# First layer moved to split float32r matmuls with on-chip operand preparation, an exactness test and a conditional fp32 recomputation

A Trainium2 kernel in raw Bass, reviewed for correctness before it was run.

## The reference

~~~python
import numpy as np
import jax
import jax.numpy as jnp
def _softmax(x, axis=-1):
    return jax.nn.softmax(x, axis=axis)
def _gelu(x):
    return jax.nn.gelu(x, approximate=True)
def _silu(x):
    return jax.nn.silu(x)
def _sigmoid(x):
    return jax.nn.sigmoid(x)
def _layernorm(x, axis=-1, eps=1e-05):
    m = jnp.mean(x, axis=axis, keepdims=True)
    v = jnp.var(x, axis=axis, keepdims=True)
    return (x - m) / jnp.sqrt(v + eps)
def _scatter_add(tgt, idx, src, axis=0):
    return tgt.at[idx].add(src)
def _segment_sum(src, seg, n):
    return jax.ops.segment_sum(src, seg, n)
kernel_name = 'mk_rec_standalone_d1_rec_r8_47feda'
def setup_inputs(seed: int=0):
    np.random.seed(seed)
    _w = jnp.asarray
    def _rec_inputs():
        import jax
        import jax.numpy as jnp
        _rk = jax.random.key(seed)
        r_x = jax.random.bernoulli(jax.random.fold_in(_rk, 1), 0.0003262, (512, 12288)).astype(jnp.float32)
        return r_x
    r_x = _rec_inputs()
    def _L0_rec_setup():
        import jax, jax.numpy as jnp
        import numpy as np
        B = 256
        IN_DIM = 12288
        H1 = 256
        H2 = 32
        key = jax.random.key(seed)
        ks = jax.random.split(key, 7)
        x = (jax.random.uniform(ks[0], (B, IN_DIM), dtype=jnp.float32) < 32.0 / IN_DIM).astype(jnp.float32)
        s1 = 1.0 / np.sqrt(IN_DIM)
        s2 = 1.0 / np.sqrt(H1)
        s3 = 1.0 / np.sqrt(H2)
        return {'x': x, 'W1': jax.random.normal(ks[1], (H1, IN_DIM), dtype=jnp.float32) * s1, 'b1': jax.random.normal(ks[2], (H1,), dtype=jnp.float32) * s1, 'W2': jax.random.normal(ks[3], (H2, H1), dtype=jnp.float32) * s2, 'b2': jax.random.normal(ks[4], (H2,), dtype=jnp.float32) * s2, 'Wout': jax.random.normal(ks[5], (1, H2), dtype=jnp.float32) * s3, 'bout': jax.random.normal(ks[6], (1,), dtype=jnp.float32) * s3}
    _L0_rec_all = _L0_rec_setup()
    _L0_rec_in = {k: v for k, v in _L0_rec_all.items() if k in ('W1', 'b1', 'W2', 'b2', 'Wout', 'bout')}
    del _L0_rec_all
    return {'r_x': r_x, 'L0_rec_W1': _L0_rec_in['W1'], 'L0_rec_b1': _L0_rec_in['b1'], 'L0_rec_W2': _L0_rec_in['W2'], 'L0_rec_b2': _L0_rec_in['b2'], 'L0_rec_Wout': _L0_rec_in['Wout'], 'L0_rec_bout': _L0_rec_in['bout']}
def reference(r_x, L0_rec_W1, L0_rec_b1, L0_rec_W2, L0_rec_b2, L0_rec_Wout, L0_rec_bout):
    import jax
    import jax.numpy as jnp
    def _L0_rec_ref(x, W1, b1, W2, b2, Wout, bout):
        import jax, jax.numpy as jnp
        import numpy as np
        B = 256
        IN_DIM = 12288
        H1 = 256
        H2 = 32
        h1 = jax.nn.relu(jnp.dot(x, W1.T) + b1)
        h2 = jax.nn.relu(jnp.dot(h1, W2.T) + b2)
        out = jnp.dot(h2, Wout.T) + bout
        return out
    y = _L0_rec_ref(r_x, L0_rec_W1, L0_rec_b1, L0_rec_W2, L0_rec_b2, L0_rec_Wout, L0_rec_bout)
    return y
_drawn_inputs = setup_inputs
def setup_inputs(seed=0):
    import zlib
    import numpy as np
    out = dict(_drawn_inputs(seed))
    spreads = {}
    factors = {'L0_rec_b1': 4.287}
    for name, (base, spread) in spreads.items():
        noise = np.random.default_rng([zlib.crc32(name.encode()), seed]).standard_normal(out[name].shape)
        drawn = base * np.exp(spread * noise) if base else spread * noise
        out[name] = jnp.asarray(drawn.astype(out[name].dtype))
    for name, factor in factors.items():
        out[name] = (out[name] * factor).astype(out[name].dtype)
    return out
~~~

## The kernel before

This version passed the check below.

~~~python
from contextlib import ExitStack
import concourse.bass as bass
from concourse import mybir
P = 128
NB = 512
T = 4
RING = 4
F32 = mybir.dt.float32
ACT = mybir.ActivationFunctionType
ALU = mybir.AluOpType
def bass_three_layer_mlp(nc: bass.Bass, x, w1, b1, w2, b2, wout, bout, out):
    chunks = x.shape[0]
    h1_halves = w1.shape[2] // T // P
    h2_dim = w2.shape[2]
    H1 = h1_halves * P
    rounds = chunks // RING
    with ExitStack() as ctx:
        def sb(name, shape, dt=F32):
            return ctx.enter_context(nc.sbuf_tensor(name, shape, dt))
        def psum(name, shape):
            return ctx.enter_context(nc.psum_tensor(name, shape, F32))
        def sem(name):
            return ctx.enter_context(nc.semaphore(name))
        x_raw = sb("x_raw", [P, RING, T * NB])
        w_raw = sb("w_raw", [P, RING, T * H1])
        zeros = sb("zeros", [P, NB])
        b1_sb = sb("b1_sb", [P, h1_halves])
        w2_sb = sb("w2_sb", [P, h1_halves, h2_dim])
        b2_sb = sb("b2_sb", [h2_dim, 1])
        wout_sb = sb("wout_sb", [h2_dim, 1])
        bout_sb = sb("bout_sb", [1, 1])
        h1 = sb("h1", [P, h1_halves, NB])
        h2 = sb("h2", [h2_dim, NB])
        y = sb("y", [1, NB])
        h1_ps = psum("h1_ps", [P, h1_halves, NB])
        h2_ps = psum("h2_ps", [h2_dim, NB])
        y_ps = psum("y_ps", [1, NB])
        x_landed = [sem(f"x_landed{s}") for s in range(RING)]
        w_landed = [sem(f"w_landed{s}") for s in range(RING)]
        small_landed = sem("small_landed")
        zeros_set = sem("zeros_set")
        chunk_used = sem("chunk_used")
        h1_summed = sem("h1_summed")
        h1_ready = sem("h1_ready")
        h2_summed = sem("h2_summed")
        h2_ready = sem("h2_ready")
        y_summed = sem("y_summed")
        y_ready = sem("y_ready")
        out_stored = sem("out_stored")
        block = ctx.enter_context(nc.Block())
        @block.sync
        def _(sp):
            def load(c, s):
                sp.dma_start(w_raw[:, s, :], w1[c]).then_inc(w_landed[s], 16)
                sp.dma_start(x_raw[:, s, :], x[c]).then_inc(x_landed[s], 16)
            for s in range(RING):
                load(s, s)
            for dst, src in ((b1_sb, b1), (w2_sb, w2), (b2_sb, b2), (wout_sb, wout), (bout_sb, bout)):
                sp.dma_start(dst[:], src).then_inc(small_landed, 16)
            with sp.Fori(1, rounds) as r:
                for s in range(RING):
                    sp.wait_ge(chunk_used, (r - 1) * RING + s + 1)
                    load(r * RING + s, s)
            sp.wait_ge(y_ready, 1)
            sp.dma_start(out, y[:]).then_inc(out_stored, 16)
            sp.wait_ge(out_stored, 16)
        @block.tensor
        def _(pe):
            pe.wait_ge(zeros_set, 1)
            for m in range(h1_halves):
                nc.tensor.matmul(h1_ps[:, m, :], zeros[:, 0:P], zeros[:], start=True, stop=False)
            with pe.Fori(0, rounds) as r:
                for s in range(RING):
                    pe.wait_ge(w_landed[s], (r + 1) * 16)
                    pe.wait_ge(x_landed[s], (r + 1) * 16)
                    for t in range(T):
                        for m in range(h1_halves):
                            last = nc.tensor.matmul(
                                h1_ps[:, m, :], w_raw[:, s, t * H1 + m * P:t * H1 + (m + 1) * P],
                                x_raw[:, s, t * NB:(t + 1) * NB], start=False, stop=False)
                    last.then_inc(chunk_used, 1)
            for m in range(h1_halves):
                nc.tensor.matmul(h1_ps[:, m, :], zeros[:, 0:P], zeros[:], start=False, stop=True).then_inc(h1_summed, 1)
            pe.wait_ge(small_landed, 16 * 5)
            for m in range(h1_halves):
                pe.wait_ge(h1_ready, m + 1)
                last = nc.tensor.matmul(h2_ps[:], w2_sb[:, m, :], h1[:, m, :],
                                        start=(m == 0), stop=(m == h1_halves - 1))
            last.then_inc(h2_summed, 1)
            pe.wait_ge(h2_ready, 1)
            nc.tensor.matmul(y_ps[:], wout_sb[:], h2[:], start=True, stop=True).then_inc(y_summed, 1)
        @block.vector
        def _(dve):
            nc.vector.memset(zeros[:], 0.0).then_inc(zeros_set, 1)
        @block.scalar
        def _(act):
            act.wait_ge(small_landed, 16 * 5)
            for m in range(h1_halves):
                act.wait_ge(h1_summed, m + 1)
                nc.scalar.activation(h1[:, m, :], h1_ps[:, m, :], ACT.Relu,
                                     bias=b1_sb[:, m:m + 1]).then_inc(h1_ready, 1)
            act.wait_ge(h2_summed, 1)
            nc.scalar.activation(h2[:], h2_ps[:], ACT.Relu, bias=b2_sb[:]).then_inc(h2_ready, 1)
            act.wait_ge(y_summed, 1)
            nc.scalar.activation(y[:], y_ps[:], ACT.Identity, bias=bout_sb[:]).then_inc(y_ready, 1)
def kernel(r_x, L0_rec_W1, L0_rec_b1, L0_rec_W2, L0_rec_b2, L0_rec_Wout, L0_rec_bout):
    import numpy as np
    import concourse.bacc as bacc
    from concourse.bass_utils import run_bass_kernel_spmd as run
    def chunked(a):
        rows, K = a.shape
        return np.ascontiguousarray(a.reshape(rows, K // (P * T), P, T).transpose(1, 2, 3, 0)).reshape(
            K // (P * T), P, T * rows)
    def halves(a):
        rows, H1 = a.shape
        return np.ascontiguousarray(a.reshape(rows, H1 // P, P).transpose(2, 1, 0))
    r_x, W1, b1, W2, b2, Wout, bout = (
        np.asarray(a) for a in (r_x, L0_rec_W1, L0_rec_b1, L0_rec_W2, L0_rec_b2, L0_rec_Wout, L0_rec_bout))
    arrays = {
        "x": chunked(r_x),
        "w1": chunked(W1),
        "b1": np.ascontiguousarray(b1.reshape(-1, P).T),
        "w2": halves(W2),
        "b2": b2.reshape(-1, 1),
        "wout": np.ascontiguousarray(Wout.T),
        "bout": bout.reshape(1, 1),
    }
    nc = bacc.Bacc("TRN2", target_bir_lowering=False, num_devices=1)
    args = [nc.dram_tensor(n, a.shape, mybir.dt.from_np(a.dtype), kind="ExternalInput").ap() for n, a in arrays.items()]
    out = nc.dram_tensor("out", (1, r_x.shape[0]), F32, kind="ExternalOutput").ap()
    bass_three_layer_mlp(nc, *args, out)
    r = run(nc, [arrays], core_ids=[0])
    return r.results[0]["out"].reshape(-1, 1)
~~~

## The change

The first layer should run on float32r operands and still give an fp32-accurate sum. W1 is split on chip into a rounded part `w_hi` and a remainder `w_lo`, and x is rounded into `x_r`, which loses nothing when x has no low mantissa bits. ScalarE sums the low 16 bits of every x word, and that sum becomes a flag. If the flag is nonzero, SP, PE and ScalarE take a branch that reloads everything, repeats the layer in plain fp32 and stores the output again.

~~~diff
--- before.py
+++ after.py
@@ -5,16 +5,22 @@
 NB = 512
 T = 4
 RING = 4
 F32 = mybir.dt.float32
+F32R = mybir.dt.float32r
+BF16 = mybir.dt.bfloat16
+U16 = mybir.dt.uint16
+I32 = mybir.dt.int32
 ACT = mybir.ActivationFunctionType
 ALU = mybir.AluOpType
+AX_X = mybir.AxisListType.X
 def bass_three_layer_mlp(nc: bass.Bass, x, w1, b1, w2, b2, wout, bout, out):
     chunks = x.shape[0]
     h1_halves = w1.shape[2] // T // P
     h2_dim = w2.shape[2]
     H1 = h1_halves * P
     rounds = chunks // RING
+    n_small = 5
     with ExitStack() as ctx:
         def sb(name, shape, dt=F32):
             return ctx.enter_context(nc.sbuf_tensor(name, shape, dt))
         def psum(name, shape):
@@ -22,9 +28,17 @@
         def sem(name):
             return ctx.enter_context(nc.semaphore(name))
         x_raw = sb("x_raw", [P, RING, T * NB])
         w_raw = sb("w_raw", [P, RING, T * H1])
-        zeros = sb("zeros", [P, NB])
+        x_r = sb("x_r", [P, RING, T * NB], F32R)
+        w_hi = sb("w_hi", [P, RING, T * H1], F32R)
+        w_lo = sb("w_lo", [P, RING, T * H1], F32R)
+        low_copy = sb("low_copy", [P, T * NB], BF16)
+        low_sums = sb("low_sums", [P, chunks])
+        low_sum = sb("low_sum", [P, 1])
+        ones = sb("ones", [P, 1])
+        inexact = sb("inexact", [1, 1])
+        zeros = sb("zeros", [P, NB], BF16)
         b1_sb = sb("b1_sb", [P, h1_halves])
         w2_sb = sb("w2_sb", [P, h1_halves, h2_dim])
         b2_sb = sb("b2_sb", [h2_dim, 1])
         wout_sb = sb("wout_sb", [h2_dim, 1])
@@ -34,76 +48,161 @@
         y = sb("y", [1, NB])
         h1_ps = psum("h1_ps", [P, h1_halves, NB])
         h2_ps = psum("h2_ps", [h2_dim, NB])
         y_ps = psum("y_ps", [1, NB])
+        inexact_ps = psum("inexact_ps", [1, 1])
         x_landed = [sem(f"x_landed{s}") for s in range(RING)]
         w_landed = [sem(f"w_landed{s}") for s in range(RING)]
         small_landed = sem("small_landed")
         zeros_set = sem("zeros_set")
-        chunk_used = sem("chunk_used")
-        h1_summed = sem("h1_summed")
-        h1_ready = sem("h1_ready")
+        ones_set = sem("ones_set")
+        x_rounded = sem("x_rounded")
+        x_checked = sem("x_checked")
+        w_hi_ready = sem("w_hi_ready")
+        w_lo_ready = sem("w_lo_ready")
+        slots_free = sem("slots_free")
+        half_summed = [sem(f"half_summed{m}") for m in range(h1_halves)]
+        h1_ready = [sem(f"h1_ready{m}") for m in range(h1_halves)]
         h2_summed = sem("h2_summed")
         h2_ready = sem("h2_ready")
         y_summed = sem("y_summed")
         y_ready = sem("y_ready")
+        low_summed = sem("low_summed")
+        inexact_summed = sem("inexact_summed")
+        inexact_ready = sem("inexact_ready")
         out_stored = sem("out_stored")
+        gx_landed = [sem(f"gx_landed{s}") for s in range(RING)]
+        gw_landed = [sem(f"gw_landed{s}") for s in range(RING)]
+        g_used = sem("g_used")
         block = ctx.enter_context(nc.Block())
+        def inexact_flag(eng):
+            eng.wait_ge(inexact_ready, 1)
+            return eng.value_load(inexact[0:1, 0:1].bitcast(I32))
         @block.sync
         def _(sp):
-            def load(c, s):
-                sp.dma_start(w_raw[:, s, :], w1[c]).then_inc(w_landed[s], 16)
-                sp.dma_start(x_raw[:, s, :], x[c]).then_inc(x_landed[s], 16)
+            def load(c, s, x_sems, w_sems):
+                sp.dma_start(w_raw[:, s, :], w1[c]).then_inc(w_sems[s], 16)
+                sp.dma_start(x_raw[:, s, :], x[c]).then_inc(x_sems[s], 16)
+            def store_y(n):
+                sp.wait_ge(y_ready, n)
+                sp.dma_start(out, y[:]).then_inc(out_stored, 16)
+                sp.wait_ge(out_stored, 16 * n)
             for s in range(RING):
-                load(s, s)
+                load(s, s, x_landed, w_landed)
             for dst, src in ((b1_sb, b1), (w2_sb, w2), (b2_sb, b2), (wout_sb, wout), (bout_sb, bout)):
                 sp.dma_start(dst[:], src).then_inc(small_landed, 16)
-            with sp.Fori(1, rounds) as r:
-                for s in range(RING):
-                    sp.wait_ge(chunk_used, (r - 1) * RING + s + 1)
-                    load(r * RING + s, s)
-            sp.wait_ge(y_ready, 1)
-            sp.dma_start(out, y[:]).then_inc(out_stored, 16)
-            sp.wait_ge(out_stored, 16)
+            with sp.Fori(0, rounds - 1) as r:
+                for s in range(RING):
+                    done = r * RING + (s + 1)
+                    sp.wait_ge(w_lo_ready, done)
+                    sp.wait_ge(x_rounded, done)
+                    sp.wait_ge(x_checked, done)
+                    load(r * RING + (s + RING), s, x_landed, w_landed)
+            store_y(1)
+            with sp.If(inexact_flag(sp) != 0):
+                for s in range(RING):
+                    load(s, s, gx_landed, gw_landed)
+                with sp.Fori(0, rounds - 1) as r:
+                    for s in range(RING):
+                        sp.wait_ge(g_used, r * RING + (s + 1))
+                        load(r * RING + (s + RING), s, gx_landed, gw_landed)
+                store_y(2)
         @block.tensor
         def _(pe):
+            def open_sums():
+                for m in range(h1_halves):
+                    last = nc.tensor.matmul(h1_ps[:, m, :], zeros[:, 0:P], zeros[:], start=True, stop=False,
+                                            skip_group_check=True)
+                return last
+            def later_layers(n):
+                for m in range(h1_halves):
+                    pe.wait_ge(h1_ready[m], n)
+                    last = nc.tensor.matmul(h2_ps[:], w2_sb[:, m, :], h1[:, m, :],
+                                            start=(m == 0), stop=(m == h1_halves - 1))
+                last.then_inc(h2_summed, 1)
+                pe.wait_ge(h2_ready, n)
+                nc.tensor.matmul(y_ps[:], wout_sb[:], h2[:], start=True, stop=True).then_inc(y_summed, 1)
             pe.wait_ge(zeros_set, 1)
-            for m in range(h1_halves):
-                nc.tensor.matmul(h1_ps[:, m, :], zeros[:, 0:P], zeros[:], start=True, stop=False)
+            open_sums().then_inc(slots_free, RING)
             with pe.Fori(0, rounds) as r:
                 for s in range(RING):
-                    pe.wait_ge(w_landed[s], (r + 1) * 16)
-                    pe.wait_ge(x_landed[s], (r + 1) * 16)
-                    for t in range(T):
+                    c = r * RING + (s + 1)
+                    pe.wait_ge(w_lo_ready, c)
+                    pe.wait_ge(x_rounded, c)
+                    for m in range(h1_halves):
+                        for t in range(T):
+                            for w in (w_hi, w_lo):
+                                last = nc.tensor.matmul(
+                                    h1_ps[:, m, :], w[:, s, t * H1 + m * P:t * H1 + (m + 1) * P],
+                                    x_r[:, s, t * NB:(t + 1) * NB], start=False, stop=False,
+                                    skip_group_check=True)
+                        last.then_inc(half_summed[m], 1)
+                        if m == h1_halves - 1:
+                            pe.wait_ge(half_summed[m], c)
+                            pe.sem_inc(slots_free, 1)
+            pe.wait_ge(small_landed, 16 * n_small)
+            later_layers(1)
+            pe.wait_ge(low_summed, 1)
+            pe.wait_ge(ones_set, 1)
+            nc.tensor.matmul(inexact_ps[:], low_sum[:], ones[:], start=True, stop=True).then_inc(inexact_summed, 1)
+            with pe.If(inexact_flag(pe) != 0):
+                open_sums()
+                with pe.Fori(0, rounds) as r:
+                    for s in range(RING):
+                        pe.wait_ge(gw_landed[s], (r + 1) * 16)
+                        pe.wait_ge(gx_landed[s], (r + 1) * 16)
                         for m in range(h1_halves):
-                            last = nc.tensor.matmul(
-                                h1_ps[:, m, :], w_raw[:, s, t * H1 + m * P:t * H1 + (m + 1) * P],
-                                x_raw[:, s, t * NB:(t + 1) * NB], start=False, stop=False)
-                    last.then_inc(chunk_used, 1)
-            for m in range(h1_halves):
-                nc.tensor.matmul(h1_ps[:, m, :], zeros[:, 0:P], zeros[:], start=False, stop=True).then_inc(h1_summed, 1)
-            pe.wait_ge(small_landed, 16 * 5)
-            for m in range(h1_halves):
-                pe.wait_ge(h1_ready, m + 1)
-                last = nc.tensor.matmul(h2_ps[:], w2_sb[:, m, :], h1[:, m, :],
-                                        start=(m == 0), stop=(m == h1_halves - 1))
-            last.then_inc(h2_summed, 1)
-            pe.wait_ge(h2_ready, 1)
-            nc.tensor.matmul(y_ps[:], wout_sb[:], h2[:], start=True, stop=True).then_inc(y_summed, 1)
+                            for t in range(T):
+                                last = nc.tensor.matmul(
+                                    h1_ps[:, m, :], w_raw[:, s, t * H1 + m * P:t * H1 + (m + 1) * P],
+                                    x_raw[:, s, t * NB:(t + 1) * NB], start=False, stop=False,
+                                    skip_group_check=True)
+                            last.then_inc(half_summed[m] if m < h1_halves - 1 else g_used, 1)
+                later_layers(2)
         @block.vector
         def _(dve):
             nc.vector.memset(zeros[:], 0.0).then_inc(zeros_set, 1)
+            nc.vector.memset(ones[:], 1.0).then_inc(ones_set, 1)
+            with dve.Fori(0, rounds) as r:
+                for s in range(RING):
+                    c = r * RING + (s + 1)
+                    dve.wait_ge(x_landed[s], (r + 1) * 16)
+                    dve.wait_ge(slots_free, c)
+                    nc.vector.tensor_copy(x_r[:, s, :], x_raw[:, s, :]).then_inc(x_rounded, 1)
+                    dve.wait_ge(w_hi_ready, c)
+                    nc.vector.tensor_tensor(w_lo[:, s, :], w_raw[:, s, :], w_hi[:, s, :].bitcast(F32),
+                                            ALU.subtract).then_inc(w_lo_ready, 1)
+            dve.wait_ge(x_checked, chunks)
+            nc.vector.tensor_reduce(low_sum[:], low_sums[:], AX_X, ALU.add).then_inc(low_summed, 1)
+            dve.wait_ge(inexact_summed, 1)
+            nc.vector.tensor_copy(inexact[:], inexact_ps[:]).then_inc(inexact_ready, 1)
         @block.scalar
         def _(act):
-            act.wait_ge(small_landed, 16 * 5)
-            for m in range(h1_halves):
-                act.wait_ge(h1_summed, m + 1)
-                nc.scalar.activation(h1[:, m, :], h1_ps[:, m, :], ACT.Relu,
-                                     bias=b1_sb[:, m:m + 1]).then_inc(h1_ready, 1)
-            act.wait_ge(h2_summed, 1)
-            nc.scalar.activation(h2[:], h2_ps[:], ACT.Relu, bias=b2_sb[:]).then_inc(h2_ready, 1)
-            act.wait_ge(y_summed, 1)
-            nc.scalar.activation(y[:], y_ps[:], ACT.Identity, bias=bout_sb[:]).then_inc(y_ready, 1)
+            def biases_and_relus(n, halves_done):
+                for m in range(h1_halves):
+                    act.wait_ge(*halves_done[m])
+                    nc.scalar.activation(h1[:, m, :], h1_ps[:, m, :], ACT.Relu,
+                                         bias=b1_sb[:, m:m + 1]).then_inc(h1_ready[m], 1)
+                act.wait_ge(h2_summed, n)
+                nc.scalar.activation(h2[:], h2_ps[:], ACT.Relu, bias=b2_sb[:]).then_inc(h2_ready, 1)
+                act.wait_ge(y_summed, n)
+                if n > 1:
+                    act.wait_ge(out_stored, 16 * (n - 1))
+                nc.scalar.activation(y[:], y_ps[:], ACT.Identity, bias=bout_sb[:]).then_inc(y_ready, 1)
+            act.wait_ge(small_landed, 16 * n_small)
+            with act.Fori(0, rounds) as r:
+                for s in range(RING):
+                    c = r * RING + (s + 1)
+                    act.wait_ge(w_landed[s], (r + 1) * 16)
+                    act.wait_ge(slots_free, c)
+                    nc.scalar.activation(w_hi[:, s, :], w_raw[:, s, :], ACT.Copy).then_inc(w_hi_ready, 1)
+                    act.wait_ge(x_landed[s], (r + 1) * 16)
+                    low = x_raw[:, s, :].bitcast(U16).rearrange("p (n h) -> p n h", h=2)[:, :, 0]
+                    nc.scalar.activation(low_copy[:], low, ACT.Copy,
+                                         accum_out=low_sums[:, bass.ds(r * RING + s, 1)]).then_inc(x_checked, 1)
+            biases_and_relus(1, [(half_summed[0], chunks), (half_summed[1], chunks)])
+            with act.If(inexact_flag(act) != 0):
+                biases_and_relus(2, [(half_summed[0], 2 * chunks), (g_used, chunks)])
 def kernel(r_x, L0_rec_W1, L0_rec_b1, L0_rec_W2, L0_rec_b2, L0_rec_Wout, L0_rec_bout):
     import numpy as np
     import concourse.bacc as bacc
     from concourse.bass_utils import run_bass_kernel_spmd as run
~~~

## The check

The check is the build for the chip, then a run in the instruction-level simulator with its race detector on. The run must end, and the outputs must be finite and agree with the reference within bounds. The ways it can end:

A. it passes
B. a data race: two accesses to the same memory (SBUF, PSUM or DRAM) that nothing orders, a PSUM bank conflict among them
C. a semaphore race: a wait that different increments can meet, or an increment or clear that is not ordered with a wait and can change what the wait sees
D. deadlock or hang: instructions wait on each other for ever, whether the build finds the cycle, the simulator stops, or the run times out
E. NaN or inf turns up in an output or on the way
F. wrong values: finite, but they differ from the reference by more than the check allows
G. a read of memory that was never written or still holds another tile's data, or an access out of bounds
H. the build refuses the kernel: no space, an operand or instruction that the hardware rules do not allow, or a check of the builder such as low-precision accumulation
I. the chip stops the program with an error

## The review, before the run

Sizes: K = 12288 gives `chunks` = 24, `rounds` = 6 and `h1_halves` = 2. SBUF use is about 125 KiB per partition. `h1_ps` takes two PSUM banks, `h2_ps` and `y_ps` one each, and `inexact_ps` starts a fifth.

**Raw ring.** SP reloads a slot after `sp.wait_ge(w_lo_ready, done)`, `x_rounded` and `x_checked`.
- `x_raw` has two readers, the DVE copy and the ScalarE check, and both are waited on.
- `w_raw` is read by ScalarE for `w_hi` and by DVE for `w_lo`. DVE waits `w_hi_ready` before the subtract, so `w_lo_ready` covers both.
- DVE never waits `w_landed`, but ScalarE does before producing `w_hi_ready`, so the order is transitive.
- SP loads 4 + 5·4 = 24 chunks. Each slot semaphore has one DMA in flight and reaches 96, matching `(r + 1) * 16`.

**Prepared ring (`x_r`, `w_hi`, `w_lo`).** Writers wait `slots_free >= c`. `open_sums().then_inc(slots_free, RING)` gives 4, and each finished chunk adds 1. Chunk c+4 therefore needs 4+c, which means PE has finished chunk c.
- The `pe.sem_inc` runs on the sequencer, and `pe.wait_ge(half_summed[m], c)` stands before it, so it cannot fire while the matmuls run.
- Matmuls complete in order, so the m = 1 signal also covers m = 0.
- The +4 and the +1 steps cannot swap, because the first chunk's matmuls follow the opening ones.
- PE waits `w_lo_ready` and `x_rounded`; `w_hi` is covered through DVE.

**Progress.** DVE, ScalarE and PE handle chunks in the same order. The first four need only the opening credit, and SP's reload needs nothing later than chunk c. No cycle was found.

**PSUM.** bf16 zero matmuls with `start=True` open both halves, and everything after accumulates. The m-outer order means `half_summed[0] >= 24` arrives while PE writes only the other bank, so ScalarE's read does not collide. The groups are never closed with `stop=True`; all `h1_ps` matmuls carry `skip_group_check=True`, and the read depends on written data, not on a stop flag.

**Flag.** All 24 columns of `low_sums` are written before `dve.wait_ge(x_checked, chunks)` lets the reduction run. `ones_set` and `low_summed` precede the flag matmul, and `inexact_ready` precedes every `value_load`. The inputs are 0.0 and 1.0 (0x3F800000), whose low half is zero, so the flag is integer 0 and the branch is skipped.

**Branch, if taken.** `half_summed[0]` reaches 48 and `g_used` 24, matching the ScalarE waits. The raw slots are idle by then, since the flag depends on every earlier reader. The second y write waits `out_stored >= 16`.

**Numerics.** `w_hi` plus the rounded remainder keeps nearly all of fp32, x is exact, and PSUM accumulates in fp32. Both SBUF inputs of the subtract start at partition 0. The matmul operands are produced as F32R.

**Doubtful places.**
- `low_copy` is the least trusted. ScalarE overwrites it on every chunk, with no wait on the previous chunk's `x_checked`. Nothing reads it and the writes come from one in-order engine, so this is write-after-write only. The same-engine hazard the Trainium skill's VectorE page documents is a read after a write. A detector that demanded a semaphore here would report it.
- The builder must accept a compute increment of 4, a register-indexed `accum_out`, and `If` on a loaded value in three engines. All look like ordinary uses. `low` is a [128, 2048] stride-2 uint16 view and matches the output shape.

Chances: A 0.74, B 0.08, C 0.03, D 0.02, E 0.01, F 0.03, G 0.02, H 0.06, I 0.01.

Forecast: A

## The result

The version failed with a data race.

~~~text
RaceCondition: Single-core race (core 0)
WRITE(low_copy) without proper synchronization with prior op WRITE(low_copy) which is Activation instruction #2, but this WRITE is only synchronized with Activation instructions through #0.
Prior Instruction I-477 : ACT Activation out=[dt.bfloat16@low_copy_set:[[2048, 128], [1, 2048]], dt.float32@low_sums_set:R[Activation_tmp_475][[24, 128], [1, 1]]] in=[dt.uint16@x_raw_set:[[16384, 128], [2, 2048]], 0, 1, 0] func=ActivationFunctionType.Copy  update:S[x_checked]++1
Current Instruction I-488 : ACT Activation out=[dt.bfloat16@low_copy_set:[[2048, 128], [1, 2048]], dt.float32@low_sums_set:R[Activation_tmp_486][[24, 128], [1, 1]]] in=[dt.uint16@x_raw_set+4096:[[16384, 128], [2, 2048]], 0, 1, 0] func=ActivationFunctionType.Copy  update:S[x_checked]++1
~~~

## The repair

A later version passed the same check. Against the failing version:

~~~diff
--- before.py
+++ after.py
@@ -32,7 +32,7 @@
         x_r = sb("x_r", [P, RING, T * NB], F32R)
         w_hi = sb("w_hi", [P, RING, T * H1], F32R)
         w_lo = sb("w_lo", [P, RING, T * H1], F32R)
-        low_copy = sb("low_copy", [P, T * NB], BF16)
+        low_copy = sb("low_copy", [P, RING, T * NB], BF16)
         low_sums = sb("low_sums", [P, chunks])
         low_sum = sb("low_sum", [P, 1])
         ones = sb("ones", [P, 1])
@@ -60,7 +60,7 @@
         w_hi_ready = sem("w_hi_ready")
         w_lo_ready = sem("w_lo_ready")
         slots_free = sem("slots_free")
-        half_summed = [sem(f"half_summed{m}") for m in range(h1_halves)]
+        half_summed = [sem("half_summed0"), slots_free]
         h1_ready = [sem(f"h1_ready{m}") for m in range(h1_halves)]
         h2_summed = sem("h2_summed")
         h2_ready = sem("h2_ready")
@@ -136,9 +136,6 @@
                                     x_r[:, s, t * NB:(t + 1) * NB], start=False, stop=False,
                                     skip_group_check=True)
                         last.then_inc(half_summed[m], 1)
-                        if m == h1_halves - 1:
-                            pe.wait_ge(half_summed[m], c)
-                            pe.sem_inc(slots_free, 1)
             pe.wait_ge(small_landed, 16 * n_small)
             later_layers(1)
             pe.wait_ge(low_summed, 1)
@@ -197,9 +194,9 @@
                     nc.scalar.activation(w_hi[:, s, :], w_raw[:, s, :], ACT.Copy).then_inc(w_hi_ready, 1)
                     act.wait_ge(x_landed[s], (r + 1) * 16)
                     low = x_raw[:, s, :].bitcast(U16).rearrange("p (n h) -> p n h", h=2)[:, :, 0]
-                    nc.scalar.activation(low_copy[:], low, ACT.Copy,
+                    nc.scalar.activation(low_copy[:, s, :], low, ACT.Copy,
                                          accum_out=low_sums[:, bass.ds(r * RING + s, 1)]).then_inc(x_checked, 1)
-            biases_and_relus(1, [(half_summed[0], chunks), (half_summed[1], chunks)])
+            biases_and_relus(1, [(half_summed[0], chunks), (half_summed[1], RING + chunks)])
             with act.If(inexact_flag(act) != 0):
                 biases_and_relus(2, [(half_summed[0], 2 * chunks), (g_used, chunks)])
 def kernel(r_x, L0_rec_W1, L0_rec_b1, L0_rec_W2, L0_rec_b2, L0_rec_Wout, L0_rec_bout):
~~~

## Which parts matter

Each of these was run through the same check:

- only the part of the repair at lines 35 to 35 (from `low_copy = sb("low_copy", [P, T * NB], BF16)`) of the failing version: was refused by the build ("AssertionError: activation free size mismatch: AP[0] has 8192 elements per partition, AP[1] has 2048 elements per partition /   line 230, in kernel: bass_three_layer_mlp(nc, *args, out) /   line 178, in bass_three_layer_mlp: @block.scalar")
- only the part of the repair at lines 200 to 202 (from `nc.scalar.activation(low_copy[:], low, ACT.Copy,`) of the failing version: was refused by the build ("IndexError: too many indices for AP: access pattern is 2-dimensional, but 3 were indexed /   line 230, in kernel: bass_three_layer_mlp(nc, *args, out) /   line 178, in bass_three_layer_mlp: @block.scalar")
- the repair without its part at lines 35 to 35 (from `low_copy = sb("low_copy", [P, T * NB], BF16)`) of the failing version: was refused by the build ("IndexError: too many indices for AP: access pattern is 2-dimensional, but 3 were indexed /   line 227, in kernel: bass_three_layer_mlp(nc, *args, out) /   line 175, in bass_three_layer_mlp: @block.scalar")
- the repair without its part at lines 63 to 63 (from `half_summed = [sem(f"half_summed{m}") for m in range(h1_halves)]`) of the failing version: deadlocked ("DeadlockException: Deadlock detected! / simulate(): machine quiescent with 8 timeline(s) still parked — deadlock: /   core 0 I-242: parked on SemWait { wait: SyncWait { sync_type: semaphore, id: 114, ant_name: Some("w_lo_ready"), wait_mode: sem_ge_reg, wait_value: None, wait_reg: Some("PE_tmp_239") }, receive_overhead_ns: 12 }")
- the repair without its part at lines 139 to 141 (from `if m == h1_halves - 1:`) of the failing version: failed with a semaphore race ("SemaphoreRace: Activation (I-471) waits for semaphore $115 slots_free >= 5, which can be met by PE (I-258) (incremented it to 5) and also by PE (I-260) (incremented it to 6): on hardware the wait may pass after either.")
- the repair without its part at lines 200 to 202 (from `nc.scalar.activation(low_copy[:], low, ACT.Copy,`) of the failing version: was refused by the build ("AssertionError: activation free size mismatch: AP[0] has 8192 elements per partition, AP[1] has 2048 elements per partition /   line 227, in kernel: bass_three_layer_mlp(nc, *args, out) /   line 175, in bass_three_layer_mlp: @block.scalar")

## Why

The fault is a scratch buffer with one slot: `low_copy = sb("low_copy", [P, T * NB], BF16)`. In the ScalarE loop every chunk writes all of it with `nc.scalar.activation(low_copy[:], low, ACT.Copy,`. Of its two outputs, only the `accum_out` column changes from chunk to chunk.

The message names two such writes. The earlier one reads `x_raw` at offset 0, which is slot 0. The later one reads at `+4096` uint16 elements, which is slot 1, since a slot holds `T * NB` = 2048 fp32 words.

Take s=0 and s=1 of the first round and list what ScalarE has waited for before the second write:
- `small_landed` and the `w_landed` and `x_landed` values of slots 0 and 1. These come from SP's opening loads, which wait for nothing.
- `slots_free` >= 1 and then >= 2. Both are met by `open_sums().then_inc(slots_free, RING)`, which adds 4 and depends only on `zeros_set`.

None of these follows from a ScalarE instruction having completed. The first write signals through `x_checked`, but ScalarE never waits on that semaphore. This fits "only synchronized with Activation instructions through #0". The `w_hi` copy and the check would then be #1 and #2, though that numbering is a reading of the message. The checker did not accept program order on ScalarE as ordering these two SBUF writes.

In the repair, the declaration at line 35 and the write `low_copy[:, s, :]` remove the race. Neighbouring chunks now write different bytes. A slot is written again four chunks later, and that write is ordered by waits already present. Chunk k's check raises `x_checked` to k+1. SP waits `sp.wait_ge(x_checked, done)` with done = k+1 before it reloads the slot for chunk k+4. ScalarE waits for that load with `act.wait_ge(x_landed[s], (r + 1) * 16)` before it checks chunk k+4. This is a real order, not a silenced report.

The two edits need each other. With either alone the build refuses the kernel, for a size mismatch or for too many indices.

The rest of the repair touches the `slots_free` credit, not `low_copy`. `half_summed[1]` becomes `slots_free` itself, the PE's wait and `sem_inc` go, and ScalarE's wait becomes `RING + chunks` = 28. These edits also depend on each other.
- Without the line 63 part, `slots_free` stays at 4. For the fifth chunk, ScalarE's and DVE's `slots_free` waits for 5 stand ahead of the writes that produce `w_lo`. PE's `w_lo_ready` wait stands ahead of the matmuls, so PE stays parked there. Nothing is left that adds credit.
- Without the removal at lines 139 to 141, each chunk adds two credits. The value goes 4, 5, 6, and the wait for 5 can be met by two increments, as that run reported.

Both of those failures belong to half-applied edits, not to the failing version. The smallest repair that the code suggests is the declaration and the indexed write alone, with the original credit scheme kept: not run. The part at lines 200 to 202 also contains the changed `biases_and_relus` line, so no run separates the two. It is therefore not settled whether the original `pe.wait_ge` and `pe.sem_inc` pair would have passed once the race was gone.

## On a chip

No chip run is shown. By the code, nothing reads `low_copy`, and the sums go to a separate `low_sums` column per chunk, so no order of the two writes can change an output. The Trainium skill's PSUM page calls the ScalarE queue strict FIFO, but nothing shown measures the order in which two overlapping ScalarE writes land in SBUF.

## The review in hindsight

The review found the exact place and called it the least trusted, then let it go: "Nothing reads it and the writes come from one in-order engine, so this is write-after-write only." It added that a detector wanting a semaphore "would report it", yet gave B only 0.08.

The step that went wrong was to judge the lines by harm to the result, while the check runs a race detector on accesses. It assumed without support that in-order issue on ScalarE counts as order.

Two things in the code pointed the other way. ScalarE has no wait on `x_checked`, and counting the first two chunks shows that the opening credit of 4 and the first loads satisfy every wait it has made by the second check. PE's `pe.wait_ge(half_summed[m], c)`, a wait on the engine's own semaphore, shows that the kernel does not take the issue of a matmul for its completion before a sequencer increment. Two ScalarE instructions are a different case, so this is a hint and not a proof. The review rightly used that line to clear `slots_free`, but did not ask of `low_copy` what shows that the earlier write has completed.

Its account of the raw ring, `x_checked` included, holds; that same chain orders slot reuse in the repaired version.

## What to carry to other kernels

When a change adds an instruction for its side output, such as `accum_out`, treat its main output as a buffer too: list its writers and find the wait or explicit drain that orders each pair. A scratch tile rewritten every trip by one engine was reported as a race although nothing read it, so issue order on that engine did not satisfy the detector. Here, giving the scratch as many slots as the ring let existing waits order the reuse, because SP's reload waits on the scratch writer's `x_checked` and ScalarE waits on that reload; check for such a chain before relying on it elsewhere. If a credit semaphore changes its incrementer, change its declaration, increments and waits together: the partial versions ended in a deadlock and a semaphore race.
